# A change to a kernel

A Trainium2 kernel in raw Bass. Each change is traced through the code before it is run; then its result is given, and at the end why.

## The inputs

The reference program's inputs, by name, type and shape:

~~~text
L0_attn_x: float32 [8, 256, 128]
L0_attn_Wz: float32 [128, 128]
L0_attn_bz: float32 [128]
L0_attn_Wh: float32 [128, 128]
L0_attn_bh: float32 [128]
L0_ffn_Wqkv: float32 [6, 128, 3072]
L0_ffn_q_scale: float32 [6, 64]
L0_ffn_k_scale: float32 [6, 64]
L0_ffn_Wo: float32 [6, 1024, 128]
L0_ffn_ln_g: float32 [6, 128]
L0_ffn_ln_b: float32 [6, 128]
L0_ffn_W1: float32 [6, 128, 682]
L0_ffn_b1: float32 [6, 682]
L0_ffn_W2: float32 [6, 341, 128]
L0_ffn_b2: float32 [6, 128]
L1_attn_Wqa: float32 [128, 64]
L1_attn_Wqb: float32 [64, 128]
L1_attn_Wkva: float32 [128, 32]
L1_attn_Wkvb: float32 [32, 64]
L1_attn_Wout: float32 [128, 128]
L1_attn_bout: float32 [128]
L1_ffn_W1: float32 [8, 128, 512]
L1_ffn_b1: float32 [8, 512]
L1_ffn_W2: float32 [8, 512, 128]
L1_ffn_b2: float32 [8, 128]
L1_ffn_Wg: float32 [128, 8]
L1_ffn_bg: float32 [8]
~~~

## The kernel

This version passes the check below. Parts that the changes do not touch are left out, as marked.

~~~python
import math
from contextlib import ExitStack
import numpy as np
import concourse.bass as bass
from concourse import mybir
from concourse.bass import ds
F32 = mybir.dt.float32
BF16 = mybir.dt.bfloat16
I32 = mybir.dt.int32
U32 = mybir.dt.uint32
ALU = mybir.AluOpType
ACT = mybir.ActivationFunctionType
AX = mybir.AxisListType
P = 128
D = 128
NB, SEQ = 8, 256
NT = SEQ // P
DEPTH = 6
HEADS, DH = 16, 64
INNER = HEADS * DH
WIN = 32
NWT = P // WIN
NW = SEQ // WIN
HH = HEADS // 2
QK_SCALE = 8.0
HP = HH // 2
UPB = NT * 2
FF = int(D * 4 * 2 / 3)
FC = math.ceil(FF / P)
FSZ = [min(P, FF - P * c) for c in range(FC)]
QH, KVH, QL, KVL, QD = 16, 4, 64, 32, 8
GRP = QH // KVH
NE, DFF = 8, 512
EC = DFF // P
# ... lines 35 to 38 left out
EPS = 1e-5
NEG = -1e30
MAGIC = float(0x5F3759DF)
# ... lines 42 to 48 stand in the diff
CONST_N = _at
class Signal:
    def __init__(self, sem, per=1, credit=0):
        self.sem, self.per, self.credit = sem, per, credit
    def after(self, n, k=None):
        return (n + self.credit) * self.per + (self.per if k is None else k) if self.per > 1 else n + self.credit + 1
    def start(self, eng):
        if self.credit:
            eng.sem_inc(self.sem, self.credit * self.per)
def steps(eng, count, lag):
    for s in range(lag):
        yield s, (lambda d, s=s: s >= d)
    with eng.Fori(lag, count) as s:
        yield s, (lambda d: True)
    for s in range(count, count + lag):
        yield s, (lambda d, s=s: s - d < count)
def mixed_kernel(nc, A, out):
    with ExitStack() as ctx:
        def sb(name, shape, dt=F32):
            return ctx.enter_context(nc.sbuf_tensor(name, shape, dt))
        def sig(name, per=1, credit=0):
            return Signal(ctx.enter_context(nc.semaphore(name)), per, credit)
        bank = [ctx.enter_context(nc.psum_tensor(f"bank{i}", [P, 512], F32)) for i in range(8)]
        const = sb("const", [P, CONST_N])
        def cst(name):
            a, b = CONST_COLS[name]
            return const[:, a:b]
        ident = cst("ident")
        rot_base = cst("rot").rearrange("p (t k d) -> p t k d", t=NT, k=4)
        rope = cst("rope")
        bandrhs = sb("bandrhs", [P, 512], BF16)
        bandsel = sb("bandsel", [P, NT, P], BF16)
        causal = sb("causal", [P, NT, 512], BF16)
# ... lines 82 to 88 stand in the diff
        lnst = sb("lnst", [P, NT, 6])
        lnmv = sb("lnmv", [P, NT, 2])
        lnve = sb("lnve", [P, NT])
# ... lines 92 to 94 left out
        xnT = xnF[:, 0:SEQ]
# ... lines 96 to 100 left out
        rot = sb("rot_t", [P, NT, 4, DH])
        xs = sb("xs", [P, SEQ])
        sq = sb("sq", [P, HEADS, DH])
# ... lines 104 to 109 left out
        t1 = sb("t1", [P, 2, HH, DH])
        t2 = sb("t2", [P, 2, HH, DH])
        qr = sb("qr", [P, UPB, HH * DH])
# ... lines 113 to 115 left out
        vS = sb("vS", [P, UPB, 2, HP, DH])
# ... lines 117 to 125 left out
        w2 = sb("w2", [P, FC, D])
        lngb = sb("lngb", [P, 2])
        b1c = sb("b1c", [P, 2, FC])
        b2c = sb("b2c", [P, 1])
        gs = sb("gs", [P, FC, SEQ])
# ... lines 131 to 154 stand in the diff
        wve, wy = sb("wve", [P, TILES]), sb("wy", [P, TILES])
        wnorm = attT[:, :, :].rearrange("p c k -> p (c k)").rearrange("p (t d) -> p t d", d=P)
        xn1 = vS[:, :, :, :, :].rearrange("p j e q d -> p (j e q d)")
        wg, bgb, b2e = sb("wg", [P, NE]), sb("bgb", [P, NE]), sb("b2e", [NE, D])
        dlg, dmx = sb("dlg", [P, TILES, NE]), sb("dmx", [P, TILES, 8])
# ... lines 160 to 166 left out
        late = vBD[:, :, :, :, :, :].rearrange("p h w e q d -> p (h w e q d)")
# ... lines 168 to 177 left out
        zeroed, zeroed_dve = sig("zeroed"), sig("zeroed_dve")
        x_turned, x_kept = sig("x_turned"), sig("x_kept")
        ln_in = sig("ln_in", credit=1)
        ln_t1 = sig("ln_t1", credit=1)
        ln_tok = sig("ln_tok", credit=1)
        ln_stats = sig("ln_stats", credit=1)
# ... lines 184 to 187 left out
        ln_out = sig("ln_out", credit=1)
# ... lines 189 to 208 left out
        sq_half, q_add, k_add, q_norm, k_norm = (sig(x, credit=2) for x in ("sq_half", "q_add", "k_add", "q_norm", "k_norm"))
        v_dma = [sig(f"v_dma{j}", per=16 * (10 if j % NT == 0 else 8), credit=1) for j in range(UPB)]
        h_mm, f_mm = sig("h_mm", per=FC), sig("f_mm")
        g_act, h_mul = sig("g_act", per=FC), sig("h_mul", per=FC, credit=2)
        f_res = sig("f_res", credit=NB)
        add_u = sig("add_u")
# ... lines 215 to 241 stand in the diff
            eng.sem_inc(held.sem, 1)
        def col(t, a):
            return t[:, a:a + 1]
        def wide_turn(pe, w, g, src, bank_):
            for t in range(TG):
                mm = pe.transpose(bank_[:, t * P:(t + 1) * P], src(g * TG + t), ident)
# ... lines 248 to 262 left out
        def wide_rsqrt(pool, w):
            pool.wait_ge(w_mv.sem, w_mv.after(w))
            pool.tensor_scalar(wve[:, :], wmv[:, :, 1], EPS, 1.0, ALU.add, ALU.mult).then_inc(w_ve.sem, 1)
# ... lines 266 to 275 left out
        def ln_turn_in(pe, i, src, dst):
            pe.wait_ge(ln_in.sem, ln_in.after(i))
            pe.wait_ge(ln_tok.sem, ln_tok.after(i - 1))
            for t in range(NT):
                mm = pe.transpose(dst[:, t * P:(t + 1) * P], src[:, t * P:(t + 1) * P], ident)
            mm.then_inc(ln_t1.sem, 1)
        def ln_keep(act, i, src):
            act.wait_ge(ln_t1.sem, ln_t1.after(i))
            act.wait_ge(ln_stats.sem, ln_stats.after(i - 1))
            act.activation(lnk[:, :, :].rearrange("p t d -> p (t d)"), src, ACT.Copy).then_inc(ln_tok.sem, 1)
# ... lines 286 to 291 left out
        def ln_moments(dve, i):
            dve.wait_ge(ln_tok.sem, ln_tok.after(i))
            for t in range(NT):
                ins = dve.bn_stats(lnst[:, t, :], lnk[:, t, :])
            ins.then_inc(ln_st.sem, 1)
            dve.wait_ge(ln_st.sem, ln_st.after(i))
            dve.wait_ge(ln_ve.sem, ln_ve.after(i - 1))
            hold(dve)
            for t in range(NT):
                ins = dve.bn_aggr(lnmv[:, t, :], lnst[:, t, :])
            ins.then_inc(ln_mv.sem, 1)
        def ln_rsqrt(pool, i):
            pool.wait_ge(ln_mv.sem, ln_mv.after(i))
            pool.wait_ge(ln_stats.sem, ln_stats.after(i - 1))
            hold(pool)
            pool.tensor_scalar(lnve[:, :], lnmv[:, :, 1], EPS, 1.0, ALU.add, ALU.mult).then_inc(ln_ve.sem, 1)
            pool.wait_ge(ln_ve.sem, ln_ve.after(i))
            pool.tensor_tensor(lny[:, :], lnve[:, :], mhalf[:, 0:NT], ALU.pow).then_inc(ln_rs.sem, 1)
        def ln_normalise(dve, i):
            dve.wait_ge(ln_rs.sem, ln_rs.after(i))
            dve.wait_ge(ln_t2.sem, ln_t2.after(i - 1))
            for t in range(NT):
                ins = dve.tensor_scalar(lnx[:, t, :], lnk[:, t, :], lnmv[:, t, 0:1], lny[:, t:t + 1],
                                        ALU.subtract, ALU.mult)
            ins.then_inc(ln_stats.sem, 1)
# ... lines 317 to 327 left out
        def seq_cols(b, n=SEQ, off=0):
            return ds(b * SEQ + off, n) if not isinstance(b, int) else slice(b * SEQ + off, b * SEQ + off + n)
# ... lines 330 to 397 left out
        def layers_pe(pe):
            for i, j, live, has, unit in units(pe):
# ... lines 400 to 453 left out
                if has(F_S):
# ... lines 455 to 461 left out
                    for p in range(HP):
                        for w in range(NWT):
                            k0 = (t * NWT + w) * WIN
# ... lines 465 to 508 left out
        def layers_act(act):
            for i, j, live, has, unit in units(act):
# ... lines 511 to 554 left out
                if has(F_S):
                    _, slot, n = unit(F_S)
                    act.wait_ge(s_max.sem, s_max.after(n))
                    for hd in range(HH):
                        ins = act.activation(pr[:, slot % 2, hd, :], bank[5][:, hd * 64:(hd + 1) * 64], ACT.Exp,
                                             bias=mx[:, slot % 2, hd:hd + 1])
# ... lines 561 to 563 left out
                if j == UPB - 1 and live(2):
# ... lines 565 to 567 left out
                    act.activation(xnF[:, :], bank[3][:, 0:SEQ], ACT.Identity, bias=lngb[:, 1:2],
                                   scale=lngb[:, 0:1]).then_inc(ln_out.sem, 1)
# ... lines 570 to 587 left out
        def layers_dve(dve):
            for i, j, live, has, unit in units(dve):
# ... lines 590 to 612 left out
                if has(F_P):
                    _, slot, n = unit(F_P)
                    par = slot % 2
# ... lines 616 to 628 left out
                if has(F_S):
                    _, slot, n = unit(F_S)
                    dve.wait_ge(s_mm.sem, s_mm.after(n))
                    dve.tensor_reduce(mx[:, slot % 2, :], bank[5][:, :].rearrange("p (h k) -> p h k", h=HH), AX.X, ALU.max,
                                      negate=True).then_inc(s_max.sem, 1)
# ... lines 634 to 637 left out
                if has(F_P):
                    _, slot, n = unit(F_P)
                    par = slot % 2
# ... lines 641 to 747 left out
        def layer_sp(sp, layer, last):
            def moves(i, *slots):
                for j in slots:
# ... lines 751 to 754 left out
                    for dst, src in value_moves(j // NT, j % NT, j):
                        sp.dma_start(dst, src).then_inc(v_dma[j].sem, 16)
# ... lines 757 to 773 left out
        def layers_sp(sp):
# ... lines 775 to 780 left out
            layer_sp(sp, DEPTH - 1, True)
        def tail_loads(sp):
            def load(dst, src, **how):
                sp.dma_start(dst, src, **how).then_inc(ld_tail.sem, 16)
            load(wqa[:, :], A["L1_attn_Wqa"])
# ... lines 786 to 795 stand in the diff
            load(wg[:, :], A["L1_ffn_Wg"])
            load(bgb[:, :], A["L1_ffn_bg"].rearrange("(o e) -> o e", o=1).broadcast_to([P, NE]))
        def swap_weights(dve):
            dve.wait_ge(ld_tail.sem, 16 * TAIL_LOADS)
            dve.tensor_copy(wvb[:, :].rearrange("k (r d) -> k r d", r=KVH), wkvn[:, :, :, 1])
            dve.tensor_copy(wkb[:, 0, :].rearrange("k (r j d) -> k r j d", r=KVH, j=GRP),
                            wkvn[:, :, :, 0].unsqueeze(2).broadcast_to([KVL, KVH, GRP, QD])).then_inc(cswap.sem, 1)
# ... lines 803 to 858 left out
        def gru_dve(dve):
# ... lines 860 to 869 left out
            def scan(g):
# ... lines 871 to 873 left out
                dve.tensor_scalar(za, zs, -1.0, 1.0, ALU.mult, ALU.add).then_inc(gru_a.sem, 1)
                dve.scalar_tensor_tensor(out=zb, in0=bank[2 * (g % 2) + 1][:, :], scalar=bzh[:, 1:2], in1=zs,
                                         op0=ALU.add, op1=ALU.mult).then_inc(gru_b.sem, 1)
# ... lines 877 to 886 left out
                dve.tensor_tensor(x, x, hs, ALU.add).then_inc(gru_res.sem, 1)
# ... lines 888 to 894 left out
            for g in range(NGR - 3, NGR):
                ins = stats(g)
# ... lines 897 to 1149 stand in the diff
                wide_turn(pe, 2, g, xcols, bank[g])
            for g in range(NGR):
# ... lines 1152 to 1169 left out
        def gate_act(act):
            for g in range(NGR):
                act.wait_ge(w_turn.sem, w_turn.after(NGR + g))
                act.activation(acc[:, g * GW:(g + 1) * GW], bank[g][:, :], ACT.Copy).then_inc(w_keep.sem, 1)
# ... lines 1174 to 1176 left out
            act.activation(dexp[:, :], ddiff[:, :], ACT.Exp).then_inc(d_e.sem, 1)
# ... lines 1178 to 1212 left out
                ins = dve.tensor_tensor(dw[:, m], cst("iota").unsqueeze(1).broadcast_to([P, TILES, NE]),
                                        by_expert(dixf[:, :, m]), ALU.is_equal)
# ... lines 1215 to 1248 left out
        def experts_act(act):
            act.preload_act_table(ACT.Gelu)
            for s, e, first, second, n in expert_slots(act):
                if first:
                    act.wait_ge(e_down.sem, e_down.after(n - 2))
                    for hb in range(2):
                        act.wait_ge(e_up.sem, e_up.after(2 * n + hb))
                        for c in range(2):
                            ch = 2 * hb + c
                            ins = act.activation(eh[:, e % 2, ch, :], bank[2 * (e % 2) + hb][:, c * SEQ:(c + 1) * SEQ], ACT.Gelu,
                                                 bias=b1e[:, e * EC + ch:e * EC + ch + 1])
                        ins.then_inc(e_gelu.sem, 1)
        def experts_dve(dve):
            dve.wait_ge(d_acc.sem, d_acc.after(NGR - 1))
            for s, e, first, second, n in expert_slots(dve):
                if second:
                    m, pe_e = n - 1, (e - 1) % NE
                    b = s if e else s - 1
                    dve.wait_ge(e_down.sem, e_down.after(m))
                    dve.wait_ge(e_acc.sem, e_acc.after(m - 1))
# ... lines 1269 to 1276 left out
                    ins.then_inc(e_acc.sem, 1)
        block = ctx.enter_context(nc.Block())
        @block.sync
        def _(sp):
            for x in credited["sp"]:
                x.start(sp)
            sp.dma_start(const[:, :], A["const"]).then_inc(ld_const.sem, 16)
            sp.dma_start(xtok[:, :, :], A["L0_attn_x"].rearrange("b (t p) d -> p (b t) d", p=P)).then_inc(ld_x.sem, 16)
            for m, (w, b) in enumerate((("L0_attn_Wz", "L0_attn_bz"), ("L0_attn_Wh", "L0_attn_bh"))):
                sp.dma_start(wzh[:, m, :], A[w]).then_inc(ld_gru.sem, 16)
                sp.dma_start(bzh[:, m:m + 1], A[b].rearrange("(p o) -> p o", o=1), allow_slow_non_contiguous=True).then_inc(ld_gru.sem, 16)
            tail_loads(sp)
            layers_sp(sp)
# ... lines 1290 to 1296 stand in the diff
                sp.dma_start(out[ds(b, 1)].rearrange("b (t p) d -> p (b t) d", p=P),
                             acc[:, seq_cols(b)].rearrange("p (t d) -> p t d", t=NT)).then_inc(st_out.sem, 16)
            sp.wait_ge(st_out.sem, 16 * NB)
        @block.gpsimd
        def _(pool):
# ... lines 1302 to 1309 left out
            pool.tensor_copy(bandrhs[:, :], cst("band")).then_inc(cast_done.sem, 1)
            pool.tensor_copy(bandsel[:, :, :], cst("bandsel").rearrange("p (t q) -> p t q", t=NT)).then_inc(cast_done.sem, 1)
            pool.tensor_copy(causal[:, :, :], cst("causal").rearrange("p (t q) -> p t q", t=NT)).then_inc(cast_done.sem, 1)
            pool.tensor_copy(identb[:, :], ident).then_inc(cast_done.sem, 1)
# ... lines 1314 to 1318 left out
        def _(act):
# ... lines 1320 to 1322 left out
            act.wait_ge(zeroed_dve.sem, 1)
# ... lines 1324 to 1327 left out
            experts_act(act)
        @block.vector
        def _(dve):
# ... lines 1331 to 1343 stand in the diff
            lat_dve(dve)
            gate_dve(dve)
            experts_dve(dve)
        @block.tensor
        def _(pe):
# ... lines 1349 to 1352 left out
            pe.wait_ge(zeroed_dve.sem, 1)
# ... lines 1354 to 1357 left out
def constants():
    c = np.zeros((P, CONST_N), np.float32)
    def put(name, v):
        a, b = CONST_COLS[name]
        c[:v.shape[0], a:b] = v.reshape(v.shape[0], b - a)
# ... lines 1363 to 1370 left out
    scale = base[None, :] ** power[:, None]
    cos, sin = np.cos(freqs), np.sin(freqs)
    rot = np.zeros((SEQ, 4, DH))
    for m, s in ((0, QK_SCALE * scale), (2, 1.0 / scale)):
        rot[:, m] = np.concatenate([cos * s, cos * s], -1)
        rot[:, m + 1] = np.concatenate([-sin * s, sin * s], -1)
    put("rot", rot.reshape(NT, P, 4, DH).transpose(1, 0, 2, 3).astype(f32))
    inv8 = (f32(1.0) / f32(10000.0) ** (np.arange(0, QD, 2, dtype=f32) / f32(QD))).astype(f32)
    ang = (tok[:, None] * inv8[None, :]).astype(np.float64)
    pair = (np.arange(P) % QD) // 2
    sign = np.where(np.arange(P) % 2 == 0, -1.0, 1.0)[:, None]
# ... lines 1382 to 1388 stand in the diff
    edge = np.where(j < WIN, NEG, 0.0) + 0.0 * i
    put("band", np.tile(np.concatenate([band, edge], 0), (1, HH)).astype(f32))
    sel = np.zeros((2 * WIN, NT, P), f32)
# ... lines 1392 to 1395 left out
    tri = np.where(rows[None, :] <= rows[:, None], 0.0, NEG)
    put("causal", np.stack([np.tile(tri, (1, 4)), np.tile(np.concatenate([0.0 * tri, tri], 1), (1, 2))], 1).astype(f32))
# ... lines 1398 to 1402 left out
def kernel(**inputs):
# ... lines 1404 to 1408 left out
    A = {}
    for name, a in arrays.items():
        A[name] = nc.dram_tensor(f"in_{name}_dram", a.shape, mybir.dt.from_np(a.dtype), kind="ExternalInput").ap()
# ... lines 1412 to 1415 left out
~~~

## The check

Each version is built for the chip and then run in the instruction-level simulator with its race detector on. The run must end, and the outputs must be finite and agree with the reference within bounds. A version can fail by a data race, a semaphore race, a deadlock, NaN or inf, wrong values, a read of memory that it has not written, or a refusal by the build. The simulator fills memory that was never written with NaN and refuses most reads of bytes that still belong to an earlier tile.

## Change 1, to the kernel above

~~~diff
--- before.py
+++ after.py
@@ -42,7 +42,7 @@
 NR_STEPS = 11
 CONST_COLS = {}
 _at = 0
-for _name, _n in (("ident", P), ("rot", NT * 4 * DH), ("rope", 2 * SEQ), ("rowmask", GRP), ("zsel", P), ("iota", NE),
+for _name, _n in (("ident", P), ("rot", NT * 4 * DH), ("rope", 2 * SEQ), ("rowmask", GRP), ("iota", NE),
                   ("band", 512), ("bandsel", NT * P), ("causal", NT * 512)):
     CONST_COLS[_name] = (_at, _at + _n)
     _at += _n
@@ -82,7 +82,6 @@
         identb = sb("identb", [P, P], BF16)
         xT = sb("xT", [P, NB * SEQ])
         uT = sb("uT", [P, NB * SEQ])
-        lnin = sb("lnin", [P, SEQ])
         lns = sb("lns", [P, SEQ])
         lnk = sb("lnk", [P, NT, P])
         lnx = sb("lnx", [P, NT, P])
@@ -131,24 +130,21 @@
         hT = sb("hT", [P, FC, SEQ])
         wqa, wqb, wkva = sb("wqa", [P, QL]), sb("wqb", [QL, 2, P]), sb("wkva", [P, KVL])
         wkvn, wkb, wvb = sb("wkvn", [KVL, KVH, QD, 2]), sb("wkb", [KVL, 2, P]), sb("wvb", [KVL, KVH * QD])
-        woutp, boutc = sb("woutp", [P, GRP, D]), sb("boutc", [P, 1])
+        wout, boutc = sb("wout", [P, D]), sb("boutc", [P, 1])
         cqa, ckva = sb("cqa", [QL, SEQ]), sb("ckva", [KVL, SEQ])
-        cq, ck = sb("cq", [P, SEQ]), sb("ck", [P, SEQ])
+        ck = sb("ck", [P, SEQ])
         cvn = sb("cvn", [P, NT, KVH, QD])
-        cvp = sb("cvp", [P, NT, KVH, 32])
-        zsel = cst("zsel")
-        ZK = GRP * P // 32
-        crs = sb("crs", [P, NT, 2, ZK])
-        cmx, cnb = sb("cmx", [P, GRP]), sb("cnb", [P, 3, GRP])
+        conesb = sb("conesb", [P, GRP, 32])
+        cnb = sb("cnb", [P, KVH, GRP])
         late = kBD[:, :, :, :, :].rearrange("p h q e k -> p (h q e k)")
-        ckm = late[:, 0:1024].rearrange("p (j k) -> p j k", j=GRP)
+        ckm = late[:, 0:2048].rearrange("p (j k) -> p j k", j=2 * GRP)
         ct = late[:, 2048:3072].rearrange("p (m k) -> p m k", m=2)
-        cp = late[:, 3072:4608].rearrange("p (g k) -> p g k", g=3)
-        cpT = [vS[:, i].rearrange("p e q d -> p (e q d)") for i in range(UPB)] + [t1[:, i].rearrange("p h d -> p (h d)") for i in range(2)]
-        NTB = len(cpT)
-        cos_ = t2[:, :, :, :].rearrange("p m h d -> p m (h d)")
+        cq = late[:, 3072:3584]
+        cp = qr[:, :, :]
+        cpT = [vS[:, r].rearrange("p e q d -> p (e q d)") for r in range(KVH)]
+        cvj = sq[:, :, :].rearrange("p h d -> p (h d)").rearrange("p (k r j x) -> p k r j x", k=NT, r=KVH, j=GRP)
         late = attT[:, :, :].rearrange("p c k -> p (c k)")
-        con = late[:, 0:1024].rearrange("p (t k) -> p t k", t=NT)
+        con, crd = late[:, 0:SEQ], late[:, SEQ:2 * SEQ]
         zs, za = (t1[:, i].rearrange("p h d -> p (h d)") for i in range(2))
         zb, hs = (t2[:, i].rearrange("p h d -> p (h d)") for i in range(2))
         wst, wmv = sb("wst", [P, TILES, 6]), sb("wmv", [P, TILES, 2])
@@ -215,27 +211,27 @@
         cswap, cvones = sig("cswap"), sig("cvones")
         lat_mm, lat_ev, c_pq, c_pk, c_pv = (sig(x, credit=2) for x in ("lat_mm", "lat_ev", "c_pq", "c_pk", "c_pv"))
         c_mq, c_mk, c_cq, c_ck, cv_ev, c_cv = (sig(x, credit=2) for x in ("c_mq", "c_mk", "c_cq", "c_ck", "cv_ev", "c_cv"))
-        c_ckm = sig("c_ckm", per=3)
-        c_s, c_max, c_nb, c_exp, c_pt, c_ptev = (sig(x, credit=24) for x in ("c_s", "c_max", "c_nb", "c_exp", "c_pt", "c_ptev"))
-        c_o = sig("c_o", credit=6)
-        c_oev, c_z, c_rz, c_nrm = (sig(x, credit=4) for x in ("c_oev", "c_z", "c_rz", "c_nrm"))
-        c_out = [sig(f"c_out{t}", per=16 * KVH) for t in range(NT)]
-        c_back = [sig(f"c_back{t}", per=16 * KVH, credit=1) for t in range(NT)]
-        c_y, c_res = sig("c_y", credit=3), sig("c_res", credit=3)
+        c_ckm = sig("c_ckm", per=2)
+        c_s, c_max, c_exp, c_pt = (sig(x, credit=12) for x in ("c_s", "c_max", "c_exp", "c_pt"))
+        c_pta, c_ptd = sig("c_pta", credit=6), sig("c_ptd", credit=6)
+        c_vz, c_one = sig("c_vz"), sig("c_one")
+        c_o = sig("c_o")
+        c_rz, c_nrm = sig("c_rz"), sig("c_nrm", credit=2)
+        c_y, c_res = sig("c_y"), sig("c_res", credit=3)
         d_lmm, d_e, d_ch = sig("d_lmm"), sig("d_e"), sig("d_ch")
         d_wT, d_wTev, d_b2, d_acc = (sig(x) for x in ("d_wT", "d_wTev", "d_b2", "d_acc"))
         e_gelu, e_up, e_down, e_acc = sig("e_gelu", credit=4), sig("e_up"), sig("e_down", credit=2), sig("e_acc", credit=2)
-        TAIL_LOADS = 9 + KVH
+        TAIL_LOADS = 10
         credited = {
             "pe": (ln_t1, ln_t2, q_mm, k_mm, v_mm, qt_mm, kt_mm, s_mm, pt_mm, o_mm, ot_mm, y_mm,
-                   lat_mm, c_pq, c_pk, c_pv, c_s, c_pt, c_o, c_z, c_y, e_down),
+                   lat_mm, c_pq, c_pk, c_pv, c_s, c_pt, e_down),
             "act": (ln_out, ln_tok, q_sq, k_sq, v_ev, qt_ev, kt_ev, p_exp, pt_ev, ot_ev,
-                    cv_ev, lat_ev, c_oev, c_exp, c_ptev, e_gelu),
+                    cv_ev, lat_ev, c_exp, c_pta, e_gelu),
             "dve": (ln_in, ln_st, ln_mv, ln_stats, q_mul, k_mul, s_max, p_sum, p_inv, o_norm,
                     ss_red, u_res, h_mul, f_res,
-                    c_mq, c_mk, c_max, c_nb, c_rz, c_nrm, c_res, e_acc),
+                    c_mq, c_mk, c_max, c_ptd, c_nrm, c_res, e_acc),
             "pool": (tabs, ln_ve, ln_rs, sq_half, q_add, k_add, q_norm, k_norm, c_cq, c_ck, c_cv),
-            "sp": tuple(v_dma) + tuple(c_back),
+            "sp": tuple(v_dma),
         }
         LN_C = DEPTH * NB
         def hold(eng):
@@ -786,10 +782,7 @@
             load(wqb[:, 0, :], A["L1_attn_Wqb"])
             load(wkva[:, :], A["L1_attn_Wkva"])
             load(wkvn[:, :, :, :], A["L1_attn_Wkvb"].rearrange("k (r d m) -> k r d m", r=KVH, d=QD))
-            sp.wait_ge(zeroed_dve.sem, 1)
-            for r in range(KVH):
-                load(woutp[32 * r:32 * r + QD, :, :],
-                     A["L1_attn_Wout"][r * GRP * QD:(r + 1) * GRP * QD, :].rearrange("(j d) n -> d j n", j=GRP))
+            load(wout[:, :], A["L1_attn_Wout"])
             load(boutc[:, :], A["L1_attn_bout"].rearrange("(p o) -> p o", o=1), allow_slow_non_contiguous=True)
             load(b1e[:, :], A["L1_ffn_b1"].rearrange("e (c p) -> p (e c)", p=P), allow_slow_non_contiguous=True)
             load(b2e[:, :], A["L1_ffn_b2"])
@@ -897,253 +890,231 @@
             ins.then_inc(w_st.sem, 1)
             dve.wait_ge(w_back.sem, w_back.after(NGR - 1))
             wide_normalise(dve, 1, xtok)
-        GROUPS = ([(0, r, 0, GRP, 1) for r in range(KVH)] + [(1, r, j, 2, 2) for j in (0, 2) for r in range(KVH)])
-        NG = len(GROUPS)
-        G_T = 2
-        O_SLOT = KVH + 2
-        obank = (bank[4], bank[1])
-        def lagged(g, lag, live):
-            k = g - lag
-            return (live(1), 1, k) if k >= 0 else (live(2), 2, k + NG)
+        QUADS = ((0, 0, GRP, 1), (1, 0, 2, 2), (1, 2, 2, 2))
+        NQ = len(QUADS)
+        NG = NQ * KVH
+        def pairs(eng):
+            for s in range(2):
+                yield s, s, (lambda d, s=s: s >= d)
+            with eng.Fori(1, NB // 2) as h:
+                for u in range(2):
+                    yield 2 * h + u, u, (lambda d: True)
+            for s in range(NB, NB + 2):
+                yield s, s % 2, (lambda d, s=s: s - d < NB)
         def lat_pe(pe):
+            low, high = bank[0][:, 0:SEQ], bank[0][:, SEQ:2 * SEQ]
+            def scores(a, ap, m):
+                t, j0, nh, nk = QUADS[m]
+                G = NG * a + KVH * m
+                if m == 0:
+                    pe.wait_ge(c_cq.sem, c_cq.after(a))
+                    pe.wait_ge(c_ckm.sem, c_ckm.after(a, 1))
+                if m == 1:
+                    pe.wait_ge(c_ckm.sem, c_ckm.after(a))
+                pe.wait_ge(c_exp.sem, c_exp.after(G - 1))
+                for r in range(KVH):
+                    pe.matmul(bank[4 + r][:, :], cq[32 * r:32 * r + 32, ap * SEQ + t * P:ap * SEQ + (t + 1) * P],
+                              ckm[32 * r:32 * r + 32, ap * GRP + j0:ap * GRP + j0 + nh, 0:nk * P], start=True, stop=False,
+                              skip_group_check=True)
+                for r in range(KVH):
+                    tri = causal[:, t, :].rearrange("p (h b k) -> p h b k", h=nh, b=nk)[:, :, nk - 1, :]
+                    diag = bank[4 + r][:, :].rearrange("p (h b k) -> p h b k", h=nh, b=nk)[:, :, nk - 1, :]
+                    pe.matmul(diag, identb[:, :], tri, start=False, stop=True, skip_group_check=True).then_inc(c_s.sem, 1)
+            def turns(a, m):
+                for r in range(KVH):
+                    G = NG * a + KVH * m + r
+                    pe.wait_ge(c_exp.sem, c_exp.after(G))
+                    ev, n = (c_pta, c_ptd)[r % 2], 2 * (NQ * a + m) + r // 2
+                    pe.wait_ge(ev.sem, ev.after(n - 1))
+                    for q in range(4):
+                        mm = pe.transpose(bank[2 + r % 2][:, q * P:(q + 1) * P], cp[:, r, q * P:(q + 1) * P], ident)
+                    mm.then_inc(c_pt.sem, 1)
+            def values(a, m):
+                t, j0, nh, nk = QUADS[m]
+                n = NQ * a + m
+                pe.wait_ge(c_pta.sem, c_pta.after(2 * n + 1))
+                pe.wait_ge(c_ptd.sem, c_ptd.after(2 * n + 1))
+                if m == 0:
+                    pe.wait_ge(c_cv.sem, c_cv.after(a))
+                    pe.wait_ge(c_nrm.sem, c_nrm.after(a - 1))
+                for x in range(4):
+                    j, kb = j0 + x // nk, x % nk
+                    for o, ones in ((0, False), (SEQ, True)):
+                        for r in range(KVH):
+                            mm = pe.matmul(bank[1][32 * r:32 * r + 32, o + t * P:o + (t + 1) * P],
+                                           conesb[:, j, :] if ones else cvj[:, kb, r, j, :], cpT[r][:, x * P:(x + 1) * P],
+                                           start=(x == 0 and m < 2), stop=(x == 3 and m != 1), skip_group_check=True)
+                mm.then_inc(c_o.sem, 1)
             pe.wait_ge(ld_tail.sem, 16 * TAIL_LOADS)
             pe.wait_ge(cast_done.sem, 4)
             pe.wait_ge(cswap.sem, 2)
-            pe.wait_ge(f_res.sem, f_res.after(DEPTH * NB - 1))
-            low, high = bank[0][:, 0:SEQ], bank[0][:, SEQ:2 * SEQ]
-            for s, live in steps(pe, NB, 2):
-                for g in range(NG):
+            pe.wait_ge(c_one.sem, 2)
+            pe.wait_ge(add_u.sem, 1)
+            for s, par, live in pairs(pe):
+                a, c = s - 1, s - 2
+                for m in range(NQ):
                     if live(1):
-                        b, G = s - 1, NG * (s - 1) + g
-                        t, r, j0, nh, nk = GROUPS[g]
-                        if g == 0:
-                            pe.wait_ge(c_ckm.sem, c_ckm.after(b, 2))
-                        if g == KVH:
-                            pe.wait_ge(c_ckm.sem, c_ckm.after(b))
-                            pe.wait_ge(c_cq.sem, c_cq.after(b))
-                        pe.wait_ge(c_exp.sem, c_exp.after(G - 3))
-                        sc = bank[5 + g % 3]
-                        keys = ckm[32 * r:32 * r + 32, j0:j0 + nh, 0:nk * P]
-                        pe.matmul(sc[:, :], cq[32 * r:32 * r + 32, t * P:(t + 1) * P], keys, start=True, stop=False,
-                                  skip_group_check=True)
-                        tri = causal[:, t, :].rearrange("p (h b k) -> p h b k", h=nh, b=nk)[:, :, nk - 1, :]
-                        diag = sc[:, :].rearrange("p (h b k) -> p h b k", h=nh, b=nk)[:, :, nk - 1, :]
-                        pe.matmul(diag, identb[:, :], tri, start=False, stop=True, skip_group_check=True).then_inc(c_s.sem, 1)
-                    ok, lag, k = lagged(g, G_T, live)
-                    if ok:
-                        G = NG * (s - lag) + k
-                        pe.wait_ge(c_exp.sem, c_exp.after(G))
-                        pe.wait_ge(c_ptev.sem, c_ptev.after(G - 1))
-                        for q in range(4):
-                            mm = pe.transpose(bank[3][:, q * P:(q + 1) * P], cp[:, k % 3, q * P:(q + 1) * P], ident)
-                        mm.then_inc(c_pt.sem, 1)
-                    for n in range(3):
-                        first = O_SLOT + KVH * n
-                        c, ok = (s - 1, live(1)) if first < NG else (s - 2, live(2))
-                        if g == first % NG and ok:
-                            if n == 0:
-                                pe.wait_ge(c_cv.sem, c_cv.after(c))
-                            if n < 2:
-                                pe.wait_ge(c_oev.sem, c_oev.after(2 * (c - 1) + n))
-                            pe.wait_ge(c_ptev.sem, c_ptev.after(NG * c + KVH * n + KVH - 1))
-                            set_ = GROUPS[KVH * n:KVH * n + KVH]
-                            for kb in range(set_[0][4]):
-                                for i, (t, r, j0, nh, nk) in enumerate(set_):
-                                    probs = cpT[(KVH * n + i) % NTB].rearrange("p (h b k) -> p h b k", h=nh, b=nk)[:, :, kb, :]
-                                    mm = pe.matmul(obank[t][32 * r:32 * r + 32, j0 * P:(j0 + nh) * P], cvp[:, kb, r, :], probs,
-                                                   start=(kb == 0), stop=(kb == nk - 1))
-                            mm.then_inc(c_o.sem, 1)
-                    for t, slot in ((0, 0), (1, 8)):
-                        c = s - 2
-                        if g == slot and live(2):
-                            pe.wait_ge(c_back[t].sem, c_back[t].after(c))
-                            if t == 0:
-                                pe.wait_ge(c_res.sem, c_res.after(c - 1))
-                            else:
-                                pe.wait_ge(c_nrm.sem, c_nrm.after(2 * c))
-                                if live(1):
-                                    pe.wait_ge(cv_ev.sem, cv_ev.after(s - 1))
-                            pe.matmul(bank[2][:, :], zsel, cos_[:, t, :], start=True, stop=True).then_inc(c_z.sem, 1)
-                    if g == 10 and live(2):
-                        c = s - 2
-                        pe.wait_ge(c_nrm.sem, c_nrm.after(2 * c + 1))
-                        for j in range(GRP):
-                            mm = pe.matmul(bank[2][:, 0:SEQ], woutp[:, j, :], con[:, :, j * P:(j + 1) * P],
-                                           start=(j == 0), stop=(j == GRP - 1))
-                        mm.then_inc(c_y.sem, 1)
-                    if g == 3 and live(1):
-                        b = s - 1
+                        scores(a, 1 - par, m)
+                    if m == 0:
+                        if live(0):
+                            pe.wait_ge(c_mq.sem, c_mq.after(s - 1))
+                            ln_turn_in(pe, LN_C + s, lns, low)
                         if live(2):
-                            pe.wait_ge(c_nrm.sem, c_nrm.after(2 * (s - 2)))
-                        for t in range(NT):
-                            mm = pe.matmul(bank[2][:, t * 32:(t + 1) * 32], ckva[:, t * P:(t + 1) * P], wvb[:, :], start=True, stop=True)
-                        mm.then_inc(c_pv.sem, 1)
-                    if live(0):
-                        if g == 0:
-                            pe.wait_ge(c_mq.sem, c_mq.after(s - 1))
-                            ln_turn_in(pe, LN_C + s, lnin, low)
-                        if g == 6:
+                            values(c, 2)
+                        if live(1):
+                            pe.wait_ge(c_mq.sem, c_mq.after(a))
+                            for t in range(NT):
+                                mm = pe.matmul(high[:, t * 32:(t + 1) * 32], ckva[:, t * P:(t + 1) * P], wvb[:, :], start=True, stop=True)
+                            mm.then_inc(c_pv.sem, 1)
+                    if m == 1:
+                        if live(0):
+                            if live(1):
+                                pe.wait_ge(cv_ev.sem, cv_ev.after(a))
                             ln_turn_out(pe, LN_C + s, high)
-                        if g == 7:
-                            pe.wait_ge(ln_out.sem, ln_out.after(LN_C + s))
-                            pe.matmul(low[0:QL, :], wqa[:, :], xnT[:, :], start=True, stop=True)
-                            pe.matmul(high[0:KVL, :], wkva[:, :], xnT[:, :], start=True, stop=True).then_inc(lat_mm.sem, 1)
-                        if g == 8:
+                        if live(1):
+                            values(a, 0)
+                        if live(2):
+                            pe.wait_ge(c_nrm.sem, c_nrm.after(c))
+                            if live(0):
+                                pe.wait_ge(ln_tok.sem, ln_tok.after(LN_C + s))
+                            pe.matmul(low, wout[:, :], con, start=True, stop=True).then_inc(c_y.sem, 1)
+                    if m == 2:
+                        if live(0):
                             pe.wait_ge(lat_ev.sem, lat_ev.after(s))
-                            for m in range(2):
-                                mm = pe.matmul(bank[0][:, m * SEQ:(m + 1) * SEQ], wkb[:, m, :], ckva[:, :], start=True, stop=True)
+                            for x in range(2):
+                                mm = pe.matmul(bank[0][:, x * SEQ:(x + 1) * SEQ], wkb[:, x, :], ckva[:, :], start=True, stop=True)
                             mm.then_inc(c_pk.sem, 1)
-                        if g == 9:
+                        if live(1):
+                            values(a, 1)
+                        if live(0):
                             pe.wait_ge(c_mk.sem, c_mk.after(s))
-                            for m in range(2):
-                                mm = pe.matmul(bank[0][:, m * SEQ:(m + 1) * SEQ], wqb[:, m, :], cqa[:, :], start=True, stop=True)
+                            for x in range(2):
+                                mm = pe.matmul(bank[0][:, x * SEQ:(x + 1) * SEQ], wqb[:, x, :], cqa[:, :], start=True, stop=True)
                             mm.then_inc(c_pq.sem, 1)
+                    if live(1):
+                        turns(a, m)
+                    if m == 1 and live(0):
+                        pe.wait_ge(ln_out.sem, ln_out.after(LN_C + s))
+                        if live(2):
+                            pe.wait_ge(c_res.sem, c_res.after(c))
+                        pe.matmul(low[0:QL, :], wqa[:, :], xnT[:, :], start=True, stop=True)
+                        pe.matmul(high[0:KVL, :], wkva[:, :], xnT[:, :], start=True, stop=True).then_inc(lat_mm.sem, 1)
         def lat_act(act):
             act.preload_act_table(ACT.Exp)
-            for s, live in steps(act, NB, 2):
-                for g in range(NG):
-                    ok, lag, k = lagged(g, G_T, live)
-                    if ok:
-                        G = NG * (s - lag) + k
-                        act.wait_ge(c_pt.sem, c_pt.after(G))
-                        used = (k - NTB) // KVH
-                        act.wait_ge(c_o.sem, c_o.after(3 * (s - lag) + used))
-                        act.activation(cpT[k % NTB], bank[3][:, :], ACT.Copy).then_inc(c_ptev.sem, 1)
-                    if live(1):
-                        G = NG * (s - 1) + g
-                        t, r, j0, nh, nk = GROUPS[g]
-                        act.wait_ge(c_nb.sem, c_nb.after(G))
-                        act.wait_ge(c_pt.sem, c_pt.after(G - 3))
-                        n = nk * P
-                        for hh in range(nh):
-                            ins = act.activation(cp[:, g % 3, hh * n:(hh + 1) * n], bank[5 + g % 3][:, hh * n:(hh + 1) * n],
-                                                 ACT.Exp, scale=QD ** -0.5, bias=cnb[:, g % 3, hh:hh + 1])
-                        ins.then_inc(c_exp.sem, 1)
-                    for t, slot in ((0, 7), (1, 3)):
-                        c, ok = (s - 1, live(1)) if t == 0 else (s - 2, live(2))
-                        if g == slot and ok:
-                            act.wait_ge(c_o.sem, c_o.after(3 * c + 2 * t))
-                            act.wait_ge(c_nrm.sem, c_nrm.after(2 * (c - 1) + t))
-                            act.activation(cos_[:, t, :], obank[t][:, :], ACT.Copy).then_inc(c_oev.sem, 1)
-                    if live(0):
-                        if g == 0:
-                            ln_keep(act, LN_C + s, bank[0][:, 0:SEQ])
-                        if g == 6:
+            for s, par, live in pairs(act):
+                a = s - 1
+                for m in range(NQ):
+                    t, j0, nh, nk = QUADS[m]
+                    if m == 2 and live(0):
+                        act.wait_ge(lat_mm.sem, lat_mm.after(s))
+                        act.wait_ge(c_pq.sem, c_pq.after(s - 1))
+                        act.wait_ge(c_pv.sem, c_pv.after(s - 1))
+                        act.activation(cqa[:, :], bank[0][0:QL, 0:SEQ], ACT.Copy, scale=QD ** -0.5)
+                        act.activation(ckva[:, :], bank[0][0:KVL, SEQ:2 * SEQ], ACT.Copy).then_inc(lat_ev.sem, 1)
+                    for r in range(KVH):
+                        if live(1):
+                            G = NG * a + KVH * m + r
+                            act.wait_ge(c_max.sem, c_max.after(G))
+                            act.wait_ge(c_pt.sem, c_pt.after(G - KVH))
+                            n = nk * P
+                            for hh in range(nh):
+                                ins = act.activation(cp[:, r, hh * n:(hh + 1) * n], bank[4 + r][:, hh * n:(hh + 1) * n],
+                                                     ACT.Exp, bias=cnb[:, r, hh:hh + 1])
+                            ins.then_inc(c_exp.sem, 1)
+                        if r == 0 and m == 0 and live(0):
+                            act.wait_ge(ln_t1.sem, ln_t1.after(LN_C + s))
+                            act.wait_ge(ln_stats.sem, ln_stats.after(LN_C + s - 1))
+                            act.activation(lnk[:, :, :].rearrange("p t d -> p (t d)"), bank[0][:, 0:SEQ], ACT.Copy).then_inc(ln_tok.sem, 1)
+                        if r == 0 and m == 1 and live(0):
                             act.wait_ge(ln_t2.sem, ln_t2.after(LN_C + s))
                             act.wait_ge(lat_mm.sem, lat_mm.after(s - 1))
                             act.activation(xnT[:, :], bank[0][:, SEQ:2 * SEQ], ACT.Copy).then_inc(ln_out.sem, 1)
-                        if g == 7:
-                            act.wait_ge(lat_mm.sem, lat_mm.after(s))
-                            act.wait_ge(c_pq.sem, c_pq.after(s - 1))
-                            act.wait_ge(c_pv.sem, c_pv.after(s - 1))
-                            act.activation(cqa[:, :], bank[0][0:QL, 0:SEQ], ACT.Copy)
-                            act.activation(ckva[:, :], bank[0][0:KVL, SEQ:2 * SEQ], ACT.Copy).then_inc(lat_ev.sem, 1)
-                    if live(1) and g == 3:
-                        b = s - 1
-                        act.wait_ge(c_pv.sem, c_pv.after(b))
-                        act.wait_ge(c_cv.sem, c_cv.after(b - 1))
-                        act.activation(cvn[:, :, :, :].rearrange("p t r d -> p (t r d)"), bank[2][:, 0:NT * KVH * QD],
-                                       ACT.Copy).then_inc(cv_ev.sem, 1)
+                    if live(1):
+                        if m == 0:
+                            act.wait_ge(c_pv.sem, c_pv.after(a))
+                            act.wait_ge(c_cv.sem, c_cv.after(a - 1))
+                            act.activation(cvn[:, :, :, :].rearrange("p t r d -> p (t r d)"),
+                                           bank[0][:, SEQ:SEQ + NT * KVH * QD], ACT.Copy).then_inc(cv_ev.sem, 1)
+                        for r in (0, 2):
+                            act.wait_ge(c_pt.sem, c_pt.after(NG * a + KVH * m + r))
+                            act.activation(cpT[r], bank[2][:, :], ACT.Copy).then_inc(c_pta.sem, 1)
         def lat_dve(dve):
             dve.wait_ge(f_res.sem, f_res.after(DEPTH * NB - 1))
             dve.tensor_tensor(xT[:, :], xT[:, :], uT[:, :], ALU.add).then_inc(add_u.sem, 1)
             dve.wait_ge(add_u.sem, 1)
             dve.wait_ge(ld_tail.sem, 16 * TAIL_LOADS)
-            for s, live in steps(dve, NB, 2):
-                for g in range(NG):
-                    if live(0) and g == 0:
-                        dve.wait_ge(ln_t1.sem, ln_t1.after(LN_C + s - 1))
-                        dve.tensor_copy(lnin[:, :], xT[:, seq_cols(s)]).then_inc(ln_in.sem, 1)
-                    i = LN_C + s
+            for s, par, live in pairs(dve):
+                a, c = s - 1, s - 2
+                if live(0):
+                    dve.wait_ge(ln_t1.sem, ln_t1.after(LN_C + s - 1))
+                    dve.tensor_copy(lns[:, :], xT[:, seq_cols(s)]).then_inc(ln_in.sem, 1)
+                for m in range(NQ):
+                    t, j0, nh, nk = QUADS[m]
+                    if m == 1 and live(0):
+                        ln_normalise(dve, LN_C + s)
                     if live(1):
-                        G = NG * (s - 1) + g
-                        t, r, j0, nh, nk = GROUPS[g]
-                        dve.wait_ge(c_s.sem, c_s.after(G))
-                        dve.wait_ge(c_nb.sem, c_nb.after(G - 1))
-                        dve.tensor_reduce(cmx[:, 0:nh], bank[5 + g % 3][:, :].rearrange("p (h k) -> p h k", h=nh), AX.X,
-                                          ALU.max).then_inc(c_max.sem, 1)
-                    if live(0) and g == 1:
-                        ln_moments(dve, i)
+                        for r in range(KVH):
+                            G = NG * a + KVH * m + r
+                            dve.wait_ge(c_s.sem, c_s.after(G))
+                            dve.tensor_reduce(cnb[:, r, 0:nh], bank[4 + r][:, :].rearrange("p (h k) -> p h k", h=nh), AX.X,
+                                              ALU.max, negate=True).then_inc(c_max.sem, 1)
+                    if m == 0:
+                        if live(0):
+                            ln_moments(dve, LN_C + s)
+                        if live(2):
+                            dve.wait_ge(c_o.sem, c_o.after(NQ * c + 2))
+                            dve.reciprocal(crd, bank[1][:, SEQ:2 * SEQ]).then_inc(c_rz.sem, 1)
+                            dve.wait_ge(c_rz.sem, c_rz.after(c))
+                            dve.tensor_tensor(con, bank[1][:, 0:SEQ], crd, ALU.mult).then_inc(c_nrm.sem, 1)
+                    if m == 1 and live(2):
+                        dve.wait_ge(c_y.sem, c_y.after(c))
+                        dve.scalar_tensor_tensor(out=xT[:, seq_cols(c)], in0=bank[0][:, 0:SEQ], scalar=boutc[:, 0:1],
+                                                 in1=xT[:, seq_cols(c)], op0=ALU.add, op1=ALU.add).then_inc(c_res.sem, 1)
+                    if m == 2 and live(0):
+                        dve.wait_ge(c_pk.sem, c_pk.after(s))
+                        dve.wait_ge(c_ck.sem, c_ck.after(s - 1))
+                        dve.tensor_tensor(ct[:, 1, :], bank[0][:, :], rope, ALU.mult).then_inc(c_mk.sem, 1)
+                        dve.wait_ge(c_pq.sem, c_pq.after(s))
+                        dve.wait_ge(c_cq.sem, c_cq.after(s - 1))
+                        dve.tensor_tensor(ct[:, 0, :], bank[0][:, :], rope, ALU.mult).then_inc(c_mq.sem, 1)
                     if live(1):
-                        dve.wait_ge(c_max.sem, c_max.after(G))
-                        dve.wait_ge(c_exp.sem, c_exp.after(G - 3))
-                        dve.tensor_scalar(cnb[:, g % 3, 0:nh], cmx[:, 0:nh], -(QD ** -0.5), None, ALU.mult).then_inc(c_nb.sem, 1)
-                    if live(0) and g == 5:
-                        ln_normalise(dve, i)
-                    for t, slot in ((0, 9), (1, 5)):
-                        c, ok = (s - 1, live(1)) if t == 0 else (s - 2, live(2))
-                        if g == slot and ok:
-                            dve.wait_ge(c_out[t].sem, c_out[t].after(c))
-                            dve.wait_ge(c_back[t].sem, c_back[t].after(c - 1))
-                            dve.reciprocal(crs[:, t, 1, :], crs[:, t, 0, :]).then_inc(c_rz.sem, 1)
-                    for t, slot in ((0, 1), (1, 9)):
-                        c = s - 2
-                        if g == slot and live(2):
-                            dve.wait_ge(c_z.sem, c_z.after(2 * c + t))
-                            dve.wait_ge(c_y.sem, c_y.after(c - 1))
-                            dve.tensor_tensor(con[:, t, :], cos_[:, t, :], bank[2][:, :], ALU.mult).then_inc(c_nrm.sem, 1)
-                    if g == 11 and live(2):
-                        c = s - 2
-                        dve.wait_ge(c_y.sem, c_y.after(c))
-                        dve.scalar_tensor_tensor(out=xT[:, seq_cols(c)], in0=bank[2][:, 0:SEQ], scalar=boutc[:, 0:1],
-                                                 in1=xT[:, seq_cols(c)], op0=ALU.add, op1=ALU.add).then_inc(c_res.sem, 1)
-                    if live(0):
-                        if g == 8:
-                            dve.wait_ge(c_pk.sem, c_pk.after(s))
-                            dve.wait_ge(c_ck.sem, c_ck.after(s - 1))
-                            dve.tensor_tensor(ct[:, 1, :], bank[0][:, :], rope, ALU.mult).then_inc(c_mk.sem, 1)
-                        if g == 9:
-                            dve.wait_ge(c_pq.sem, c_pq.after(s))
-                            dve.wait_ge(c_cq.sem, c_cq.after(s - 1))
-                            dve.tensor_tensor(ct[:, 0, :], bank[0][:, :], rope, ALU.mult).then_inc(c_mq.sem, 1)
+                        for r in (1, 3):
+                            dve.wait_ge(c_pt.sem, c_pt.after(NG * a + KVH * m + r))
+                            dve.tensor_copy(cpT[r], bank[3][:, :]).then_inc(c_ptd.sem, 1)
         def lat_pool(pool):
+            pool.memset(conesb[:, :, :], 0.0).then_inc(c_one.sem, 1)
+            pool.wait_ge(c_one.sem, 1)
+            for j in range(GRP):
+                ins = pool.memset(conesb[:, j, j * QD:(j + 1) * QD], 1.0)
+            ins.then_inc(c_one.sem, 1)
             pool.wait_ge(add_u.sem, 1)
-            def prepare(s):
-                def mask_keys(j, k0, k1):
-                    pool.tensor_tensor(ckm[:, j:j + 2, k0:k1], ck[:, k0:k1].unsqueeze(1).broadcast_to([P, 2, k1 - k0]),
-                                       cst("rowmask")[:, j:j + 2].unsqueeze(2).broadcast_to([P, 2, k1 - k0]),
-                                       ALU.mult).then_inc(c_ckm.sem, 1)
+            pool.memset(cvj, 0.0).then_inc(c_vz.sem, 1)
+            pool.wait_ge(c_vz.sem, 1)
+            def prepare(s, par):
+                def mask_keys(k0):
+                    pool.tensor_tensor(ckm[:, par * GRP:(par + 1) * GRP, k0:k0 + P], ck[:, k0:k0 + P].unsqueeze(1).broadcast_to([P, GRP, P]),
+                                       cst("rowmask").unsqueeze(2).broadcast_to([P, GRP, P]), ALU.mult).then_inc(c_ckm.sem, 1)
                 pool.wait_ge(c_mk.sem, c_mk.after(s))
                 pool.tensor_tensor(ck[:, :], ct[:, 1, 0:SEQ], ct[:, 1, SEQ:], ALU.add).then_inc(c_ck.sem, 1)
                 pool.wait_ge(c_ck.sem, c_ck.after(s))
-                pool.wait_ge(c_s.sem, c_s.after(NG * s - KVH - 1))
+                pool.wait_ge(c_s.sem, c_s.after(NG * (s - 1) - 1))
+                mask_keys(0)
                 pool.wait_ge(c_mq.sem, c_mq.after(s))
-                pool.tensor_tensor(cq[:, 0:P], ct[:, 0, 0:P], ct[:, 0, SEQ:SEQ + P], ALU.add)
-                mask_keys(0, 0, SEQ)
-                pool.wait_ge(c_s.sem, c_s.after(NG * s - 1))
-                mask_keys(2, 0, P)
-                mask_keys(2, P, SEQ)
-                pool.tensor_tensor(cq[:, P:SEQ], ct[:, 0, P:SEQ], ct[:, 0, SEQ + P:], ALU.add).then_inc(c_cq.sem, 1)
+                pool.tensor_tensor(cq[:, par * SEQ:(par + 1) * SEQ], ct[:, 0, 0:SEQ], ct[:, 0, SEQ:], ALU.add).then_inc(c_cq.sem, 1)
+                mask_keys(P)
             def values(s):
                 pool.wait_ge(cv_ev.sem, cv_ev.after(s))
                 hold(pool)
-                pool.wait_ge(c_o.sem, c_o.after(3 * s - 1))
-                hold(pool)
-                pool.tensor_copy(cvp[:, :, :, 0:QD], cvn[:, :, :, :]).then_inc(c_cv.sem, 1)
-            ln_rsqrt(pool, LN_C)
-            prepare(0)
-            with pool.Fori(1, NB) as s:
-                ln_rsqrt(pool, LN_C + s)
-                values(s - 1)
-                prepare(s)
-            values(NB - 1)
-        def lat_sp(sp):
-            def rows(t, r):
-                return cos_[32 * r + QD:32 * r + QD + 1, t, :]
-            def spread(t, r, m):
-                return crs[32 * r:32 * r + 32, t, m, :]
-            with sp.Fori(0, NB) as c:
-                for t in range(NT):
-                    sp.wait_ge(c_oev.sem, c_oev.after(2 * c + t))
-                    hold(sp)
-                    sp.wait_ge(c_rz.sem, c_rz.after(2 * (c - 1) + t))
-                    hold(sp)
-                    for r in range(KVH):
-                        sp.dma_start(spread(t, r, 0), rows(t, r)).then_inc(c_out[t].sem, 16)
-                    sp.wait_ge(c_rz.sem, c_rz.after(2 * c + t))
-                    hold(sp)
-                    for r in range(KVH):
-                        sp.dma_start(rows(t, r), spread(t, r, 1)).then_inc(c_back[t].sem, 16)
+                for j in range(GRP):
+                    ins = pool.tensor_copy(cvj[:, :, :, j, j * QD:(j + 1) * QD], cvn[:, :, :, :])
+                ins.then_inc(c_cv.sem, 1)
+            for s, par, live in pairs(pool):
+                if live(0):
+                    ln_rsqrt(pool, LN_C + s)
+                if live(1):
+                    values(s - 1)
+                if live(0):
+                    prepare(s, par)
         def gate_pe(pe):
             pe.wait_ge(c_res.sem, c_res.after(NB - 1))
             for g in range(NGR):
@@ -1290,7 +1261,6 @@
             sp.wait_ge(y_mm.sem, y_mm.after(DEPTH * NB * UPB - 1))
             sp.dma_start(w1e, A["L1_ffn_W1"].rearrange("e p f -> p e f")).then_inc(ld_exp.sem, 16)
             sp.dma_start(w2e, A["L1_ffn_W2"].rearrange("e (c p) d -> p e c d", p=P)).then_inc(ld_exp.sem, 16)
-            lat_sp(sp)
             with sp.Fori(0, NB) as b:
                 sp.wait_ge(e_acc.sem, e_acc.after(NE * b + NE - 1))
                 hold(sp)
@@ -1331,13 +1301,9 @@
             for x in credited["dve"]:
                 x.start(dve)
             dve.memset(kBD[:, :, :, :, :], 0.0)
-            dve.memset(woutp[:, :, :], 0.0)
-            dve.memset(cvp[:, :, :, :], 0.0)
             dve.memset(lns[:, 0:1], 0.0)
             dve.memset(magic[:, :], MAGIC)
             dve.memset(xs[:, 0:1], 0.0).then_inc(zeroed_dve.sem, 1)
-            dve.wait_ge(zeroed_dve.sem, 1)
-            dve.memset(cvp[:, :, :, QD:QD + 1], 1.0)
             gru_dve(dve)
             swap_weights(dve)
             layers_dve(dve)
@@ -1382,7 +1348,6 @@
     put("rope", np.concatenate([np.cos(ang)[:, pair].T, np.sin(ang)[:, pair].T * sign], 1).astype(f32))
     rows = np.arange(P)
     put("rowmask", (rows[:, None] % (GRP * QD) // QD == np.arange(GRP)[None, :]).astype(f32))
-    put("zsel", ((rows[:, None] % 32 == QD) & (rows[:, None] // 32 == rows[None, :] // 32)).astype(f32))
     put("iota", np.tile(np.arange(NE, dtype=f32), (P, 1)))
     i, j = np.arange(WIN)[:, None], np.arange(2 * WIN)[None, :]
     band = np.where((i <= j) & (j <= i + WIN), 0.0, NEG)
~~~

### Trace

**1. Hunks in order.**
- Constants: `zsel` dropped from `CONST_COLS`.
- `lnin` removed; `lns` becomes the layer-norm input.
- Buffers: `wout`, `conesb`, `cnb [P,4,4]`; `ckm` is `kBD[0:2048]` with two parities; `cq` is `kBD[3072:3584]`; `cp` on `qr`; `cpT[0..3]` on `vS`; `cvj` on `sq`; `con`, `crd` on `attT`.
- Signals: `c_ckm` per=2; `c_s`, `c_max`, `c_exp`, `c_pt` credit 12; `c_pta`, `c_ptd` credit 6; `c_o`, `c_y`, `c_rz`, `c_vz`, `c_one` without credit; `TAIL_LOADS = 10`.
- `tail_loads`: one `wout` load replaces four, and the `zeroed_dve` wait goes.
- `lat_pe`, `lat_act`, `lat_dve`, `lat_pool` rewritten: scores in banks 4 to 7, transposes in banks 2 and 3, values in bank 1, the rest in bank 0. `lat_sp` removed.
- SP block: `lat_sp` call removed.
- DVE block: `woutp` and `cvp` memsets removed.
- `constants`: `zsel` removed.

**2. Counts and credits.** Loads: wqa, wqb, wkva, wkvn, wout, boutc, b1e, b2e, wg, bgb make 10, matching `TAIL_LOADS`. The lowest targets: `c_exp.after(-1)` = 12, `c_pt.after(-4)` = 9, `c_pta.after(-1)` = 6, `c_nrm.after(-1)` = 2. In `prepare(0)`, `c_s.after(12·(-1) - 1)` = -13 + 12 + 1 = 0, met at once. `c_ckm.after(a, 1)` = 2a+1 and `.after(a)` = 2a+2 match two `mask_keys` calls a sequence. `pairs` yields s = 0, 1, then 2 to 7, then 8, 9, with `par` = s % 2, so `scores(a, 1 - par, m)` reads the parity that `prepare(a, par)` wrote.

**3. Banks 4 to 7: do row tiles collide?** The matmul for r uses partitions 32r and writes `bank[4 + r]`, one bank per row tile. `c_exp.after(G - 1)` covers the previous quad's four reads; those followed `c_max`, so DVE's reduce is done too. ACT reads after `c_max.after(G)`. `cnb[:, r]` is rewritten after `c_s(G)`, which follows the same `c_exp` wait. Ordered throughout.

**4. Banks 2 and 3, `cp`, `cpT`.** For a=0, m=0: r=0 and r=1 give n=0, r=2 and r=3 give n=1, so r=2 waits `c_pta.after(0)` = 7, the copy of r=0. `cp[:, r]` is rewritten after `c_pt.after(G - KVH)`. Can `cpT[r]` be overwritten before `values` reads it? PE issues `values(a, 0)` at m=1 before `turns(a, 1)`, and `values(c, 2)` before `turns(a, 0)`. The Trainium skill, "TensorE: Matmul & The Clock Gate", states that matmuls start and end in program order, so `c_pt` implies those reads ended. `values` waits `after(2n+1)` on both copy signals. Closed.

**5. Bank 1: do the start flags compute the right sums?** In `values`, `start=(x == 0 and m < 2)` is true for both passes of `for o, ones in ((0, False), (SEQ, True))`. Run m=0, x=0, r=0:
- o=0 writes partitions 0–31, columns 0:128, with start.
- o=256 writes partitions 0–31, columns 256:384 of the same bank, also with start.

The Trainium skill, "PSUM — Partial Sum Buffer", states that a first matmul clears the written-bits over the whole 2 KiB bank in the quadrants it writes, and that a later matmul without the flag overwrites where the bit is clear. So the o=256 matmul clears the bits of columns 0:128. At x=1 the o=0 matmul overwrites instead of adding. `cvj[:, 0, r, 1, :]` is nonzero only in columns 8:16, so rows 0–7 of the quadrant, head j=0, become 0. Heads 1 to 3 accumulate properly. The denominators survive, since o=256 starts last.

For m=1 (columns 128:256 and 384:512): x=0 is j=0, kb=0, and its numerator is lost the same way at x=1 (j=0, kb=1). Head 0 keeps only the second key block. m=2 has no start and adds onto set bits. Finding: on every schedule, head 0 of each r gives zero for tile 0 and a partial numerator for tile 1. The simulator follows these bits. The values stay finite, as the denominator holds exp(0) = 1 at least. Whether `skip_group_check=True` lets the build accept this rests on builder behaviour not printed.

**6. Bank 1 readers.** DVE waits `c_o.after(3c+2)`, reads both halves, and increments `c_nrm`; `values(a, 0)` waits `c_nrm.after(a - 1)`. `crd` to `con` goes through `c_rz`. The rewrite of `con` for c follows `c_o(3c+2)`, issued after the `wout` matmul of c−1. `crd`'s rewrite follows the same chain through `c_nrm(c-1)`. No gap.

**7. Bank 0, middle step s=3 (a=2, c=1).**
- m=0: `ln_turn_in` writes low after `c_mq(2)`. The `wvb` matmuls then write `high[:, 0:64]` with only `pe.wait_ge(c_mq.sem, c_mq.after(a))` in front. Meanwhile ACT, after `ln_t1.after(LN_C + s)`, reads `bank[0][:, 0:SEQ]` into `lnk`.
- Is the PE write ordered against that read? Between them PE runs `values(1, 2)`, waiting on `c_pta`/`c_ptd` of the previous step, and `ln_tok.after(i - 1)` covers only the previous copy. No wait on `ln_tok(LN_C + 3)` precedes the `wvb` matmuls. At s=1 not even `values` stands between.
- The bytes are disjoint, but the PSUM page says different addresses in one bank and quadrant still collide. Finding: an unordered PE write and ACT read in bank 0, at s = 1 to 7.

**8. Bank 0, m=1.** `ln_turn_out` (body left out) writes high after `cv_ev(a)`. ACT reads high into `xnT` after `ln_t2`. The `wout` matmul then writes low, waiting `c_nrm(c)` and `ln_tok`, not `ln_out(LN_C + s)`. DVE's read of low after `c_y` is also unordered with that ACT read. This is a second conflict of the same kind, from s=2. The `wqa`/`wkva` matmuls are closed by `ln_out` and `c_res`, `wkb` by `lat_ev`, `wqb` by `c_mk`. At s=8 the `wvb` write follows `c_mq(7)`, and the `wout` write follows it safely by bytes.

**9. Was bank 0 shared this way before?** In the passing code `wvb` and `woutp` outputs went to `bank[2]`, and each bank-0 write followed the preceding read through a semaphore chain. The sharing of steps 7 and 8 is new.

**10. Aliases and Pool.** `cvj` is zeroed after `add_u`, which follows the last `f_res`; PE also waits `add_u`. `sq` holds 1024 elements, and 2·4·4·32 = 1024. `cvj` is rewritten after `cv_ev(a)`, which follows `c_pv(a)`, issued after `values(a-1, 2)`: closed, though the `c_o` wait was removed. `cq` and `ckm` parities are guarded by `c_s(12(s-1)-1)`. `ck` is rewritten after `c_mk(s)`; PE's `scores(s-1, 1)` waited for both masks before `c_pk(s)`. No Pool operand is in PSUM. Earlier users of `lns` are left out.

**11. Deadlock?** At m=1, DVE's `ln_normalise` needs Pool's `ln_rsqrt`, which needs `ln_moments` at m=0. `turns(a, 1)` needs DVE's maxima, issued before the `c_y` wait. At m=2, ACT's `cqa` copy needs `lat_mm`, issued after `turns(a, 1)`, whose copies ACT and DVE do in m=1. No cycle is found.

**12. Weighing.** Two kinds of fault stand. The lost accumulation of step 5 is certain, but appears only when outputs are compared. The bank-0 conflict of step 7 lacks ordering on every schedule and is met at s=1, before the first `values` call; the check counts a PSUM bank conflict as a data race. The race detector is expected to stop the run there, with wrong values as the result if disjoint columns escape it. Forecast: a data race.

Verdict before the run: it fails with a data race (chance of passing: 4 in 100).

### Result

The version failed with a data race.

~~~text
PsumBankConflict: PSUM bank conflict (core 0): Activation READ(bank0) and the earlier PE WRITE(bank0) both use PSUM bank 0, partitions 0-31, and nothing orders them: the earlier instruction is PE instruction #11470 and engine Activation is only synchronized with PE instructions through #11468.
Prior Instruction I-6334 :  PE Matmult out=[dt.float32@bank0_set+288:[[512, 128], [1, 32]]] in=[dt.float32@wvb_set:[[32, 32], [1, 32]], dt.float32@ckva_set+128:[[256, 32], [1, 128]]] start_tensor_calc=True stop_tensor_calc=True tile_size=(32, 128) tile_position=(0, 0)  update:S[c_pv]++1
Current Instruction I-2137 : ACT Activation wait:S[ln_stats]>=50 out=[dt.float32@lnk_set:[[256, 128], [1, 256]]] in=[dt.float32@bank0_set:[[512, 128], [1, 256]], 0, 1, 0] func=ActivationFunctionType.Copy  update:S[ln_tok]++1
~~~

## Trying a fix

Step 7: the current ACT copy's `ln_stats>=50` is 48 + s - 1 + 2, so s = 1; PE #11470 is the second `wvb` matmul, two past #11468. The `wvb` write needs `ln_tok`; step 8's `wout` needs `ln_out`; step 5's start belongs only to the first numerator matmul.

~~~diff
--- before.py
+++ after.py
@@ -944,5 +944,5 @@
                             mm = pe.matmul(bank[1][32 * r:32 * r + 32, o + t * P:o + (t + 1) * P],
                                            conesb[:, j, :] if ones else cvj[:, kb, r, j, :], cpT[r][:, x * P:(x + 1) * P],
-                                           start=(x == 0 and m < 2), stop=(x == 3 and m != 1), skip_group_check=True)
+                                           start=(x == 0 and m == 0 and not ones), stop=(x == 3 and m != 1), skip_group_check=True)
                 mm.then_inc(c_o.sem, 1)
             pe.wait_ge(ld_tail.sem, 16 * TAIL_LOADS)
@@ -964,4 +964,6 @@
                         if live(1):
                             pe.wait_ge(c_mq.sem, c_mq.after(a))
+                            if live(0):
+                                pe.wait_ge(ln_tok.sem, ln_tok.after(LN_C + s))
                             for t in range(NT):
                                 mm = pe.matmul(high[:, t * 32:(t + 1) * 32], ckva[:, t * P:(t + 1) * P], wvb[:, :], start=True, stop=True)
@@ -977,5 +979,5 @@
                             pe.wait_ge(c_nrm.sem, c_nrm.after(c))
                             if live(0):
-                                pe.wait_ge(ln_tok.sem, ln_tok.after(LN_C + s))
+                                pe.wait_ge(ln_out.sem, ln_out.after(LN_C + s))
                             pe.matmul(low, wout[:, :], con, start=True, stop=True).then_inc(c_y.sem, 1)
                     if m == 2:
~~~

Both ACT reads of bank 0 now end before PE writes the bank again, and neither wait needs work that PE issues later. One start per quadrant and sequence clears the written-bits of bank 1; each other column's first matmul overwrites, and the rest add. At s = 8 the wait on `c_cv` orders `wout` after ACT's value copy. The remaining risk lies in left-out aliases of `sq`, `qr` or `vS`, and in faults that the early stop hid. Chance of passing: 80 in 100.

The patched version passed the check.

The run confirms that the three hunks together pass the check; none was tested alone, and the patched version was not run on a chip. The two waits cure the bank-0 conflicts, and the start flag restores the lost sums of step 5. Given up are the overlaps of the `wvb` matmuls with the `lnk` copy and of the `wout` matmul with the `xnT` copy. No part of the change is taken back.

## Why change 1 failed

The rule comes from the Trainium skill, "PSUM — Partial Sum Buffer": two engines collide in one bank and quadrant even at different addresses. In the passing kernel `ln_keep` made the same read, but `wvb` wrote `bank[2]`.

A chip would be harmed whenever the two accesses overlap: the same page reports `PSUM_COLLISION` and mostly wrong data for the reader.

The trace in hindsight. The forecast was right. Step 7 decided it, with the reported pair; step 12 placed it correctly at s=1.

Step 8 gives a false reason in "safely by bytes": at s=8 ScalarE's `cvn` copy reads columns 256:320 of bank 0, and disjoint bytes protect nothing within a bank and quadrant. An order does stand there in the failing code: `values(a, 0)`, issued before the `wout` matmul, waits `c_cv.after(a)`, and Pool gives that signal only after its wait on `cv_ev`. The patched version leaves this chain as it was, and passes.

Step 8 rested on the left-out `ln_turn_out`. The first result settles two doubts: the build accepted the matmuls with `skip_group_check=True`, and disjoint columns do not escape the detector. The wrong sums of step 5 were not shown by a run, since the first run stopped earlier and the patched version changes that start flag.

To carry over. When a change moves an access into free columns of a PSUM bank that another engine reads or writes, list every access to that bank and quadrant in each loop step, first and last steps included, and find the wait that orders each pair of engines; disjoint columns do not count.
